# A change to a kernel

A Trainium2 kernel in raw Bass. Each change is traced through the code before it is run; then its result is given, and at the end why.

## The inputs

From the reference program:

~~~python
kernel_name = 'mk_xattn_ffn_d2_seqx_r4_8812b3'
~~~

The reference program's inputs, by name, type and shape:

~~~text
x: float32 [4, 512, 512]
ctx_1024: float32 [4, 512, 256]
L0_xattn_in_proj_w: float32 [512, 256]
L0_xattn_conv_w: float32 [512, 4]
L0_xattn_conv_b: float32 [512]
L0_xattn_x_proj_w: float32 [48, 512]
L0_xattn_dt_proj_w: float32 [512, 16]
L0_xattn_dt_proj_b: float32 [512]
L0_xattn_A_log: float32 [512, 16]
L0_xattn_D: float32 [512]
L0_ffn_router_w: float32 [512, 8]
L0_ffn_gate_w: float32 [8, 512, 512]
L0_ffn_up_w: float32 [8, 512, 512]
L0_ffn_down_w: float32 [8, 512, 512]
L0_ffn_shared_gate_w: float32 [512, 512]
L0_ffn_shared_up_w: float32 [512, 512]
L0_ffn_shared_down_w: float32 [512, 512]
L1_xattn_in_proj_w: float32 [512, 256]
L1_xattn_conv_w: float32 [512, 1, 4]
L1_xattn_conv_b: float32 [512]
L1_xattn_x_proj_w: float32 [48, 512]
L1_xattn_dt_proj_w: float32 [512, 16]
L1_xattn_dt_proj_b: float32 [512]
L1_xattn_A_log: float32 [512, 16]
L1_xattn_D: float32 [512]
L1_ffn_gate_w: float32 [8, 512]
L1_ffn_shared_gate_w: float32 [1, 512]
L1_ffn_shared_gate_up_w: float32 [2816, 512]
L1_ffn_shared_down_w: float32 [512, 1408]
L1_ffn_w13: float32 [8, 704, 512]
L1_ffn_w2: float32 [8, 512, 352]
~~~

## The kernel

This version passes the check below. Parts that the changes do not touch are left out, as marked.

~~~python
from contextlib import ExitStack
import concourse.bass as bass
from concourse import mybir
F32 = mybir.dt.float32
I32 = mybir.dt.int32
U32 = mybir.dt.uint32
ALU = mybir.AluOpType
ACT = mybir.ActivationFunctionType
AX = mybir.AxisListType.X
P = 128
B, L, D = 4, 512, 512
T = B * L // P
NJ = D // P
DC = 256 // P
NS, NR, NTAP = 16, 16, 4
E = 8
DK = D // P
FS = 1408
SUB, FSUB = 4, FS // 4
NCHUNK = FS // P
# ... lines 21 to 23 left out
        self.F = (512, 352)[k]
        self.choices = (1, 2)[k]
        self.chunks = [(f, min(P, self.F - f)) for f in range(0, self.F, P)]
# ... lines 27 to 29 left out
        self.NL = (E, E + 1)[k]
def at_least(eng, sem, n):
    if not (isinstance(n, int) and n <= 0):
        eng.wait_ge(sem, n)
def in_pairs(eng, n, body):
    body(0, 0)
    body(1, 1)
    with eng.Fori(1, n // 2 - 1) as i:
        body(i * 2, 0)
        body(i * 2 + 1, 1)
    body(n - 2, 0)
    body(n - 1, 1)
# ... lines 42 to 46 left out
class Chain:
    def __init__(self, eng, sem, per=0, turn=0, base=0):
        self.eng, self.sem, self.n, self.turn, self.per, self.base = eng, sem, 0, turn, per, base
# ... lines 50 to 55 left out
def program(nc, x, ctxT, mix, moe0, moe1, out):
    ctx = ExitStack()
    with ctx:
        def sb(name, shape, dt=F32):
            return ctx.enter_context(nc.sbuf_tensor(name, shape, dt))
        held = []
        def sem(name):
            held.append(nc.alloc_semaphore(name=name))
            return held[-1]
        def clear_semaphores():
            nc.all_engine_barrier()
            nc.clear_and_free_semaphores(held)
            nc.all_engine_barrier()
            held.clear()
        def dram(name, shape, dt=F32):
            return nc.dram_tensor(name, shape, dt, kind="Internal").ap()
        X = sb("X", [P, T, D])
        Y = sb("Y", [P, T, L])
        big = sb("big", [P, DK * 2 * FS + NCHUNK * D])
# ... lines 75 to 79 left out
        W = sb("W", [P, 12 * 512])
# ... lines 81 to 85 left out
        zb = [W[:, 512 * i:512 * (i + 1)] for i in range(2)]
        zth = [W[:, 1024 + 512 * i:1024 + 512 * (i + 1)] for i in range(2)]
        vb = [W[:, 2048 + 512 * i:2048 + 512 * (i + 1)] for i in range(4)]
        dtwT = sb("dtwT", [P, D])
        xds = sb("xds", [P, B, L])
        cw = sb("cw", [P, NJ, NTAP])
        cbias = sb("cbias", [P, NJ])
# ... lines 93 to 99 stand in the diff
        du = [wk(2), wk(3)]
        dBu = [wk(4), wk(5)]
# ... lines 102 to 108 stand in the diff
        zero = wk(0)
        slot = sb("slot", [P, 2, T], I32)
        wgt = sb("wgt", [P, 3, T])
        eid = sb("eid", [1, 40], I32)
        bank = [ctx.enter_context(nc.psum_tensor(f"bank{i}", [P, 512], F32)) for i in range(8)]
        bc_d = dram("bc_d", [2 * B, 32, L])
        sh_d = dram("sh_d", [T, P, D])
        moes = [Moe(0), Moe(1)]
# ... lines 117 to 119 left out
        def stage_setup():
            s_x, s_z, s_c, s_zero = sem("x_in"), sem("const_set"), sem("const_done"), sem("zeroed")
            with nc.Block() as block:
                @block.sync
                def _(sp):
                    sp.dma_start(X[:, :, :], x.rearrange("(t p) d -> p t d", p=P)).then_inc(s_x, 16)
                    sp.wait_ge(s_z, 2)
                    for k in range(2):
                        n = moes[k].tiles
                        sp.dma_start(xs_d[k].rearrange("(t p) d -> p t d", p=P),
                                     zero.unsqueeze(1).broadcast_to([P, n, D])).then_inc(s_zero, 16)
                    sp.wait_ge(s_x, 16)
                    sp.wait_ge(s_zero, 32)
                @block.gpsimd
                def _(pool):
                    nc.gpsimd.memset(ident[:, :], 0.0).then_inc(s_z, 1)
# ... lines 136 to 141 stand in the diff
                    pool.wait_ge(s_c, 1)
        def stage_proj(k):
            m = mix[k]
            n = f"p{k}_"
            w_in, ctx_in = sem(n + "weights_in"), sem(n + "ctx_in")
            xp_done, xpad_done, conv_done = sem(n + "xp_done"), sem(n + "xpad_done"), sem(n + "conv_done")
            th_done, u_done, xd_done, xds_done = sem(n + "th_done"), sem(n + "u_done"), sem(n + "xd_done"), sem(n + "xds_done")
            bc_out, chain, expa, pad0 = sem(n + "bc_out"), sem(n + "chain"), sem(n + "exp_a"), sem(n + "pad0")
            XP, XD = [bank[0], bank[1]], bank[2]
            with nc.Block() as block:
                @block.sync
                def _(sp):
                    sp.dma_start(winT, m["in_proj"].rearrange("(c p) e -> p c e", p=P)).then_inc(w_in, 16)
                    sp.dma_start(cx, ctxT.rearrange("b (c p) l -> p b c l", p=P)).then_inc(ctx_in, 16)
                    sp.dma_start(xprT, m["x_proj"].rearrange("(j p) r -> p j r", p=P)).then_inc(w_in, 16)
                    sp.wait_ge(pad0, 4)
                    sp.dma_start(dtwT[0:NR, :], m["dt_proj"]).then_inc(w_in, 16)
                    sp.dma_start(cw[:, :, :], m["conv_w"].rearrange("(j p) w -> p j w", p=P)).then_inc(w_in, 16)
# ... lines 160 to 168 left out
                def _(pe):
# ... lines 170 to 177 left out
                    def batch(b):
                        for j in range(NJ):
                            at_least(pe, xpad_done, b * NJ + j - 1)
                            for c in range(DC):
                                last = nc.tensor.matmul(XP[j % 2][:, :], winT[:, c, j * P:(j + 1) * P], cx[:, b, c, :],
# ... lines 183 to 189 left out
                def _(pool):
                    nc.gpsimd.memset(dtwT[:, :], 0.0).then_inc(pad0, 1)
                    nc.gpsimd.memset(xds[:, :, :], 0.0).then_inc(pad0, 1)
# ... lines 193 to 212 left out
                def _(dve):
# ... lines 214 to 222 left out
                    def batch(b):
# ... lines 224 to 228 left out
                        for j in range(NJ):
# ... lines 230 to 233 left out
                            for w in range(1, NTAP):
                                ins = nc.vector.scalar_tensor_tensor(cv[j % 2], xpad[j % 2][:, w:w + L], cw[:, j, w:w + 1],
# ... lines 236 to 238 left out
                            ins.then_inc(conv_done, 1)
# ... lines 240 to 244 left out
        def scan_stage(k, side, pair):
            n = f"s{k}_"
            B_in, C_in = [sem(n + f"B_in{c}") for c in range(4)], [sem(n + f"C_in{c}") for c in range(4)]
            dt_done, pre_read, t_done, sp_l = sem(n + "dt_done"), sem(n + "dt_read"), sem(n + "exp_done"), sem(n + "log_done")
            poly_done, delta_done, du_done = sem(n + "poly_done"), sem(n + "delta_done"), sem(n + "du_done")
            dA_done, dBu_done, scan_done, hC_done = sem(n + "dA_done"), sem(n + "dBu_done"), sem(n + "scan_done"), sem(n + "hC_done")
            sum_done, y_done, picked, tmp_done = sem(n + "sum_done"), sem(n + "y_done"), sem(n + "picked"), sem(n + "tmp_done")
            H, YS = bank[0:4], bank[4]
# ... lines 253 to 258 stand in the diff
                    if ring[(v - d) % sums] == ring[v]:
                        return d
            def nxt(b, j):
                if isinstance(b, int) and b * NJ + j == B * NJ - 1:
                    return None
                return (b, j + 1) if j < NJ - 1 else (b + 1, 0)
            def loads(sp):
                def chunk(b, c):
                    src = bc_d[b + k * B]
                    sp.dma_start(Bb[:, 4 * c:4 * c + 4, :], src[4 * c:4 * c + 4, :].partition_broadcast(P)).then_inc(B_in[c], 16)
                    sp.dma_start(Cb[:, 4 * c:4 * c + 4, :], src[NS + 4 * c:NS + 4 * c + 4, :].partition_broadcast(P)).then_inc(C_in[c], 16)
# ... lines 270 to 314 left out
            def scalar(act):
# ... lines 316 to 335 left out
                def batch(b):
                    for j in range(NJ):
                        for i in range(NS):
# ... lines 339 to 342 left out
                            nc.scalar.activation(H[i % 4][:, :], delta[j % 2], ACT.Exp,
                                                 scale=An[:, j, i:i + 1]).then_inc(dA_done, 1)
                            if y_at + 3 <= i <= y_at + 5 and nxt(b, j):
                                prep(*nxt(b, j), i - y_at - 3)
                            side.step("act", act, b, j * NS + i)
                in_batches(act, batch)
                side.after("act", act)
            def pool_du(pool, b, j):
                g = b * NJ + j
                pool.wait_ge(delta_done, g + 1)
# ... lines 353 to 358 stand in the diff
                            s = b * 64 + j * 16 + i
                            if j == 0 and i % 4 == 0:
# ... lines 361 to 366 stand in the diff
                                pool_du(pool, *nxt(b, j))
                            side.step("pool", pool, b, j * NS + i)
                in_batches(pool, batch)
                side.after("pool", pool)
            def dve_poly(dve, b, j):
                dve.wait_ge(sp_l, b * NJ + j + 1)
                nc.vector.scalar_tensor_tensor(poly, poly, 13.0 / 16.0, expo, ALU.add, ALU.mult).then_inc(poly_done, 1)
            def dve_pick(j):
                nc.vector.copy_predicated(logp, du[j % 2].bitcast(U32), poly).then_inc(picked, 1)
            def dve_delta(dve, b, j):
                dve.wait_ge(picked, b * NJ + j + 1)
                nc.vector.tensor_tensor(delta[j % 2], logp, delta[j % 2], ALU.add).then_inc(delta_done, 1)
            def dve_hC(dve, b, j, i):
# ... lines 380 to 384 left out
                if i % per == 0:
                    at_least(dve, sum_done, g * sums + v - before(v) + 1)
                    nc.vector.tensor_tensor(hC[ring[v]], H[i % 4][:, :], Cb[:, i, :], ALU.mult).then_inc(hC_done, 1)
                else:
                    at_least(dve, hC_done, s - 1)
                    nc.vector.tensor_tensor(hC[2], H[i % 4][:, :], Cb[:, i, :], ALU.mult).then_inc(tmp_done, 1)
                    dve.wait_ge(tmp_done, g * sums + v + 1)
                    dve.wait_ge(hC_done, s)
                    nc.vector.tensor_tensor(hC[ring[v]], hC[ring[v]], hC[2], ALU.add).then_inc(hC_done, 1)
            def dve_y(dve, b, j):
                g = b * NJ + j
                dve.wait_ge(sum_done, (g + 1) * sums)
                nc.vector.scalar_tensor_tensor(Y[:, g, :], Y[:, g, :], dsk[:, j:j + 1], YS[:, :],
                                               ALU.mult, ALU.add).then_inc(y_done, 1)
            def vector(dve):
                dve_poly(dve, 0, 0)
# ... lines 401 to 412 stand in the diff
                            dve.wait_ge(dBu_done, s + 1)
                            nc.vector.tensor_tensor_scan(H[i % 4][:, :], H[i % 4][:, :], dBu[i % 2], 0.0,
                                                         ALU.mult, ALU.add).then_inc(scan_done, 1)
                            if i:
                                dve_hC(dve, b, j, i - 1)
                            elif not start:
                                dve_hC(dve, *last_group, NS - 1)
                            if i == y_at and not (isinstance(b, int) and b * NJ + j == 0):
# ... lines 421 to 438 left out
        def stage_stats(name):
            chain, ve, sd, rs = sem(name + "chain"), sem(name + "var_eps"), sem(name + "sqrt"), sem(name + "rstd")
# ... lines 441 to 453 left out
                def _(act):
                    act.wait_ge(ve, 1)
                    nc.scalar.activation(rstdx[:, :, 0], rstd[:, :, 0], ACT.Sqrt).then_inc(sd, 1)
        def stage_gate(k):
            n = f"g{k}_"
            z_done, th_done, g_done, v_done = sem(n + "z_done"), sem(n + "th_done"), sem(n + "g_done"), sem(n + "v_done")
            tr_done, x_done = sem(n + "tr_done"), sem(n + "x_done")
            with nc.Block() as block:
# ... lines 462 to 482 left out
                def _(act):
                    def batch(b):
                        for j in range(NJ):
                            t = b * NJ + j
                            act.wait_ge(z_done, t + 1)
                            at_least(act, g_done, t - 1)
                            nc.scalar.activation(zth[j % 2], zb[j % 2], ACT.Tanh).then_inc(th_done, 1)
                    in_batches(act, batch)
                @block.tensor
                def _(pe):
                    def batch(b):
                        pe.wait_ge(v_done, (b + 1) * NJ)
                        for i in range(NJ):
                            t = b * NJ + i
                            at_least(pe, x_done, t - 1)
                            for j in range(NJ):
                                last = nc.tensor.transpose(bank[i % 2][:, j * P:(j + 1) * P], vb[j][:, i * P:(i + 1) * P], ident[:, :])
                            last.then_inc(tr_done, 1)
                    in_batches(pe, batch)
        xn = [wk(0), wk(1)]
        xT = [wk(2), wk(3)]
# ... lines 504 to 511 stand in the diff
            if k == 0:
                return [W[:, 2048 * i:2048 * (i + 1)].rearrange("p (c f) -> p c f", c=DK) for i in range(3)]
            R = W if q == 0 else Y[:, :, :].rearrange("p t l -> p (t l)")
            gu = R[:, 0:DK * 2 * F].rearrange("p (c f) -> p c f", c=DK)
            dn = R[:, DK * 2 * F:DK * 2 * F + 3 * D].rearrange("p (c n) -> p c n", c=3)
            return [gu[:, :, 0:F], gu[:, :, F:2 * F], dn]
        def expert_sems(n):
            names = ("xn_done xtr_done xT_done g_done u_done s_done h_done htr_done hT_done d_done yo_done "
                     "y_out lg_done lg_read chain").split()
            return {a: sem(n + a) for a in names}
        def pe_transpose_x(pe, S, t, q, xn_step=1):
            pe.wait_ge(S["xn_done"], (t + 1) * xn_step) if xn_step == 1 else pe.wait_ge(S["xn_in"][q], (t - q) * 8 + 16)
            at_least(pe, S["xT_done"], t)
            for c in range(DK):
                last = nc.tensor.transpose(TX[:, c * P:(c + 1) * P], xn[q][:, c * P:(c + 1) * P], ident[:, :])
            last.then_inc(S["xtr_done"], 1)
        def pe_logits(pe, S, t, q, NL):
            at_least(pe, S["lg_read"], t)
            for c in range(DK):
                last = nc.tensor.matmul(LGB[:, 0:NL], xT[q][:, c * P:(c + 1) * P], rw[:, c * NL:(c + 1) * NL],
                                        start=c == 0, stop=c == DK - 1)
            last.then_inc(S["lg_done"], 1)
        def act_copy_xT(act, S, t, q):
            act.wait_ge(S["xtr_done"], t + 1)
            at_least(act, S["u_done"], t - 1)
            nc.scalar.copy(xT[q], TX[:, :]).then_inc(S["xT_done"], 1)
        def act_tanh(act, S, t, q, F):
            act.wait_ge(S["g_done"], t + 1)
            at_least(act, S["htr_done"], t - 1)
            nc.scalar.activation(sg[q][:, 0:F], G_[q][:, 0:F], ACT.Tanh, scale=0.5).then_inc(S["s_done"], 1)
        def dve_h(dve, S, t, q, F):
            dve.wait_ge(S["s_done"], t + 1)
            nc.vector.scalar_tensor_tensor(sg[q][:, 0:F], sg[q][:, 0:F], 1.0, G_[q][:, 0:F], ALU.add,
                                           ALU.mult).then_inc(S["chain"], 1)
            dve.wait_ge(S["chain"], t + 1)
            dve.wait_ge(S["u_done"], t + 1)
            nc.vector.scalar_tensor_tensor(sg[q][:, 0:F], sg[q][:, 0:F], 0.5, U_[q][:, 0:F], ALU.mult,
                                           ALU.mult).then_inc(S["h_done"], 1)
        def pe_gate_up(pe, S, t, q, w, F):
            pe.wait_ge(S["xT_done"], t + 1)
            at_least(pe, S["h_done"], t - 1)
            for dst, wm, done in ((G_[q], w[0], "g_done"), (U_[q], w[1], "u_done")):
                if "w_in" in S:
                    pe.wait_ge(*S["w_in"](t, q, done))
                for c in range(DK):
                    last = nc.tensor.matmul(dst[:, 0:F], xT[q][:, c * P:(c + 1) * P], wm[:, c, :],
                                            start=c == 0, stop=c == DK - 1)
                last.then_inc(S[done], 1)
        def pe_down(pe, S, t, q, w, chunks):
            pe.wait_ge(S["h_done"], t + 1)
            at_least(pe, S["hT_done"], t)
            for c, (f0, fn) in enumerate(chunks):
                last = nc.tensor.transpose(TH[0:fn, c * P:(c + 1) * P], sg[q][:, f0:f0 + fn], ident[:, :])
# ... lines 565 to 569 left out
            for c, (f0, fn) in enumerate(chunks):
                last = nc.tensor.matmul(YD[:, :], hT[q][0:fn, c * P:(c + 1) * P], w[2][0:fn, c, :],
                                        start=c == 0, stop=c == len(chunks) - 1)
            last.then_inc(S["d_done"], 1)
        def act_copy_hT(act, S, t, q, chunks):
            act.wait_ge(S["htr_done"], t + 1)
# ... lines 576 to 578 left out
            ins = nc.scalar.copy(hT[q][:, 0:n], TH[:, 0:n])
            if len(full) < len(chunks):
                fn = chunks[-1][1]
                ins.then_inc(S["hT_part"], 1)
                ins = nc.scalar.copy(hT[q][0:fn, n:n + P], TH[0:fn, n:n + P])
                act.wait_ge(S["hT_part"], t + 1)
            ins.then_inc(S["hT_done"], 1)
        def act_copy_y(act, S, t, q):
            act.wait_ge(S["d_done"], t + 1)
            at_least(act, S["y_out"][q], (t - q) * 8)
            nc.scalar.copy(yo[q], YD[:, :]).then_inc(S["yo_done"], 1)
        def is_last(t, n):
# ... lines 591 to 661 stand in the diff
            w_in = sem("f1_weights_in")
            NL = E + 1
            yf = Y[:, :, :].rearrange("p t l -> p (t l)")
            hF = [yf[:, FS * q:FS * (q + 1)] for q in range(2)]
            hFT = [yf[:, FS * (2 + q):FS * (3 + q)] for q in range(2)]
            parts = [(0, 4), (4, 4), (8, 3)]
            with nc.Block() as block:
                @block.sync
                def _(sp):
                    sp.dma_start(rw[:, 0:DK * NL].rearrange("p (c e) -> p c e", c=DK), w["router"].rearrange("(c p) e -> p c e", p=P)).then_inc(w_in, 16)
                    sp.dma_start(sgu, w["shared_gate_up"].rearrange("(c p) f -> p c f", p=P)).then_inc(w_in, 16)
                    sp.dma_start(sdw, w["shared_down"].rearrange("(c p) n -> p c n", p=P)).then_inc(w_in, 16)
                    def body(t, q):
                        sp.wait_ge(S["yo_done"], t + 1)
                        sp.dma_start(sh_d[t], yo[q]).then_inc(S["y_out"][q], 16)
# ... lines 677 to 680 left out
                def _(dve):
                    def norm(t, q):
                        at_least(dve, S["xtr_done"], t - 1)
                        nc.vector.tensor_scalar(xn[q], X[:, t, :], mv[:, t, 0:1], rstd[:, t, 0:1],
                                                ALU.subtract, ALU.mult).then_inc(S["xn_done"], 1)
                    def body(t, q):
# ... lines 687 to 701 left out
                        nc.vector.tensor_copy(lg[:, t, 0:NL], LGB[:, 0:NL]).then_inc(S["lg_read"], 1)
# ... lines 703 to 705 left out
                    def copy_xT(t, q):
                        act.wait_ge(S["xtr_done"], t + 1)
                        at_least(act, S["lg_done"], t - 1)
                        nc.scalar.copy(xT[q], TX[:, :]).then_inc(S["xT_done"], 1)
# ... lines 710 to 772 left out
        def stage_route(k):
            M = moes[k]
# ... lines 775 to 800 left out
                def _(pool):
                    nc.gpsimd.iota(revi, pattern=[[0, T], [-1, E]], base=E, channel_multiplier=0).then_inc(io, 1)
                    nc.gpsimd.memset(ones, 1.0).then_inc(io, 1)
                    nc.gpsimd.memset(below, 1.0).then_inc(io, 1)
                    pool.wait_ge(io, 3)
                    nc.gpsimd.affine_select(out=below, in_=below, compare_op=ALU.is_gt, fill=0.0,
                                            base=0, pattern=[[1, P]], channel_multiplier=-1).then_inc(io, 1)
                    nc.gpsimd.iota(tili, pattern=[[1, NT], [0, E]], base=0, channel_multiplier=0).then_inc(io, 1)
                @block.tensor
                def _(pe):
                    pe.wait_ge(io, 5)
                    pe.wait_ge(pfx, 1)
                    nc.tensor.matmul(bank[0][:, 0:TE], below, ohs, start=True, stop=True)
                    nc.tensor.matmul(bank[1][:, 0:TE], ones, ohs, start=True, stop=True).then_inc(pfx, 1)
                @block.scalar
                def _(act):
                    act.wait_ge(ex, 1)
                    nc.scalar.activation(exb, exb, ACT.Exp).then_inc(ex, 1)
# ... lines 819 to 890 left out
            xn_done, sc_out, ex, ex2 = sem(n + "xn_done"), [sem(n + f"scattered{q}") for q in range(2)], sem(n + "exp"), sem(n + "sig")
# ... lines 892 to 895 left out
                    def body(t, q):
                        at_least(dve, sc_out[q], (t - q) * 8 * NC)
                        nc.vector.tensor_scalar(xn[q], X[:, t, :], mv[:, t, 0:1], scale[:, t, 0:1],
                                                ALU.subtract, ALU.mult).then_inc(xn_done, 1)
# ... lines 900 to 908 left out
                    def _(act):
                        nc.scalar.activation(wgt[:, 2, :], lg[:, :, E], ACT.Exp, scale=-1.0).then_inc(ex, 1)
# ... lines 911 to 921 left out
        def stage_experts(k, w):
            M = moes[k]
            N, F, chunks, NB = M.tiles, M.F, M.chunks, M.sets
            S = expert_sems(f"e{k}_")
            S["y_out"] = [sem(f"e{k}_y_out{q}") for q in range(2)]
# ... lines 927 to 938 left out
            with nc.Block() as block:
# ... lines 940 to 947 left out
                        sp.dma_start(WS[q][0], w["gate"][e].rearrange("(c p) f -> p c f", p=P)).then_inc(wsem["g"][q % NB], 16)
# ... lines 949 to 961 left out
                def _(pool):
                    def body(t, q):
                        pool.wait_ge(S["yo_done"], t + 1)
                        pool.dma_start(ys_v[t], yo[q]).then_inc(S["y_out"][q], 16)
                    in_pairs(pool, N, body)
                    for q in range(2):
                        pool.wait_ge(S["y_out"][q], 8 * N)
                @block.vector
                def _(dve):
                    in_pairs(dve, N, lambda t, q: dve_h(dve, S, t, q, F))
                @block.scalar
                def _(act):
                    def body(t, q):
# ... lines 975 to 987 left out
                def _(pe):
                    def body(t, q):
# ... lines 990 to 993 left out
                        pe_gate_up(pe, S, t, q, WS[q], F)
                        if not is_first(t):
                            pe_down(pe, S, t - 1, 1 - q, WS[1 - q], chunks)
                        if is_last(t, N):
                            pe_down(pe, S, t, q, WS[q], chunks)
                    in_pairs(pe, N, body)
        class Nothing:
            def before(self, name, eng):
# ... lines 1002 to 1009 stand in the diff
                self.per = self.N // B
                assert self.per * B == self.N and self.per % 2 == 0
                names = "xT_done xtr_done g_done s_done h1_done u_done h_done htr_done hT_done d_done yo_done y_out g_in u_in d_in"
                self.S = {a: sem(f"e{k}_" + a) for a in names.split()}
                self.x_in = [sem(f"e{k}_x_in{q}") for q in range(2)]
                self.xs = xs_d[k].rearrange("(t p) d -> t p d", p=P)
# ... lines 1016 to 1020 left out
            def step(self, name, eng, b, n):
                steps = NJ * NS
                for p in range(n * self.per * self.PIECES // steps, (n + 1) * self.per * self.PIECES // steps):
                    f = p // self.PIECES
                    {"sp": self.sync, "pe": self.tensor, "act": self.scalar, "dve": self.vector,
                     "pool": self.nothing}[name](eng, b * self.per + f, f % 2, p % self.PIECES)
            def nothing(self, eng, t, q, m):
                pass
            def before(self, name, eng):
# ... lines 1030 to 1038 left out
            def after(self, name, eng):
                for t in (self.N, self.N + 1):
                    for m in range(self.PIECES):
                        {"sp": self.sync, "pe": self.tensor, "act": self.scalar, "dve": self.vector,
                         "pool": self.nothing}[name](eng, t, t % 2, m)
                if name == "sp":
                    eng.wait_ge(self.S["y_out"], 16 * self.N)
# ... lines 1046 to 1053 left out
            def sync(self, sp, t, q, m):
                S, N = self.S, self.N
# ... lines 1056 to 1073 left out
            def tensor(self, pe, t, q, m):
                S, N = self.S, self.N
# ... lines 1076 to 1108 left out
            def copy_xT(self, act, t, q):
                act.wait_ge(self.S["xtr_done"], t + 1)
                at_least(act, self.S["u_done"], t - 1)
                nc.scalar.copy(self.xT[q], self.TB[:, :]).then_inc(self.S["xT_done"], 1)
            def scalar(self, act, t, q, m):
                S, N = self.S, self.N
# ... lines 1115 to 1128 left out
            def vector(self, dve, t, q, m):
                S, N = self.S, self.N
                if m == 9 and self.has(t, 0, N):
                    dve.wait_ge(S["s_done"], t + 1)
                    nc.vector.scalar_tensor_tensor(self.sg, self.sg, 1.0, self.G[:, :], ALU.add, ALU.mult).then_inc(S["h1_done"], 1)
# ... lines 1134 to 1136 left out
                    nc.vector.scalar_tensor_tensor(self.sg, self.sg, 0.5, self.U[:, :], ALU.mult, ALU.mult).then_inc(S["h_done"], 1)
        def stage_combine(k):
# ... lines 1139 to 1142 left out
            x_done, ch, o_out = sem(n + "x_done"), sem(n + "chain"), sem(n + "out")
            buf = [[W[:, 512 * (3 * q + i):512 * (3 * q + i + 1)] for i in range(3)] for q in range(2)]
            o_v = out.rearrange("(t p) d -> t p d", p=P)
            with nc.Block() as block:
# ... lines 1147 to 1159 left out
                def _(pool):
                    for t in range(T):
                        at_least(pool, x_done, t - 1)
                        for c in range(NC):
                            nc.gpsimd.indirect_dma_start(
                                out=buf[t % 2][1 + c], out_offset=None, in_=ys_d[k][:, :],
                                in_offset=bass.IndirectOffsetOnAxis(ap=slot[:, c, t:t + 1].bitcast(U32), axis=0)).then_inc(ga_in[t % 2], 16)
                @block.vector
                def _(dve):
                    link = Chain(dve, ch)
                    for t in range(T):
# ... lines 1171 to 1173 left out
                        if k == 0:
                            link(nc.vector.tensor_tensor(xt, xt, buf[q][0], ALU.add))
                            dve.wait_ge(ga_in[q], (t // 2 + 1) * 16)
                            nc.vector.tensor_tensor(xt, xt, buf[q][1], ALU.add).then_inc(x_done, 1)
                        else:
                            link(nc.vector.scalar_tensor_tensor(xt, buf[q][0], wgt[:, 2, t:t + 1], xt, ALU.mult, ALU.add))
                            dve.wait_ge(ga_in[q], (t // 2 + 1) * 32)
                            link(nc.vector.scalar_tensor_tensor(xt, buf[q][1], wgt[:, 0, t:t + 1], xt, ALU.mult, ALU.add))
# ... lines 1182 to 1192 stand in the diff
        stage_proj(1)
        scan_stage(1, Experts(0, moe0), pair=True)
        clear_semaphores()
        stage_combine(0)
        stage_stats("m1_")
        stage_gate(1)
        stage_stats("n1_")
        stage_shared1(moe1)
        clear_semaphores()
# ... lines 1202 to 1205 left out
        clear_semaphores()
def kernel(**inputs):
# ... lines 1208 to 1235 left out
    moe0 = {
# ... lines 1237 to 1242 left out
    F = w13.shape[2] // 2
# ... lines 1244 to 1254 left out
~~~

## The check

Each version is built for the chip and then run in the instruction-level simulator with its race detector on. The run must end, and the outputs must be finite and agree with the reference within bounds. A version can fail by a data race, a semaphore race, a deadlock, NaN or inf, wrong values, a read of memory that it has not written, or a refusal by the build. The simulator fills memory that was never written with NaN and refuses most reads of bytes that still belong to an earlier tile.

## Change 1, to the kernel above

~~~diff
--- before.py
+++ after.py
@@ -93,7 +93,7 @@
         dtb = sb("dtb", [P, NJ])
         dsk = sb("dsk", [P, NJ])
         An = sb("An", [P, NJ, NS])
-        work = sb("work", [P, 19 * 512])
+        work = sb("work", [P, 20 * 512])
         def wk(i):
             return work[:, 512 * i:512 * (i + 1)]
         delta = [wk(0), wk(1)]
@@ -102,7 +102,10 @@
         hC = [wk(6 + i) for i in range(3)]
         expo, logp, poly = wk(9), wk(10), wk(11)
         mv = sb("mv", [P, T, 2])
-        bst = wk(0)[:, 0:12].rearrange("p (q s) -> p q s", q=2)
+        bst = sb("bst", [P, 2, 6])
+        mvr = sb("mvr", [P, NJ, 2])
+        ve = sb("ve", [P, NJ])
+        powers = sb("powers", [P, 2])
         rstd = sb("rstd", [P, T, 1])
         rstdx = sb("rstdx", [P, T, 1])
         ident = sb("ident", [P, P])
@@ -136,6 +139,8 @@
                     nc.gpsimd.memset(zero, 0.0).then_inc(s_z, 1)
                     nc.gpsimd.memset(pbias[:, 0:1], -0.75 * 3.0 ** -0.5)
                     nc.gpsimd.memset(pbias[:, 1:2], 2.0 ** -7)
+                    nc.gpsimd.memset(powers[:, 0:1], 1e-5)
+                    nc.gpsimd.memset(powers[:, 1:2], -0.5)
                     pool.wait_ge(s_z, 2)
                     nc.gpsimd.affine_select(out=ident[:, :], in_=ident[:, :], compare_op=ALU.not_equal, fill=1.0,
                                             base=0, pattern=[[-1, P]], channel_multiplier=1).then_inc(s_c, 1)
@@ -253,6 +258,7 @@
             per = 2 if pair else 1
             sums = NS // per
             y_at = 2 if pair else 1
+            side.y_done = y_done
             ring = [i % 2 for i in range(sums)] if pair else [i % 3 for i in range(NS - 1)] + [1]
             def before(v):
                 for d in range(1, sums + 1):
@@ -353,6 +359,7 @@
                 nc.gpsimd.tensor_tensor(du[j % 2], delta[j % 2], Y[:, g, :], ALU.mult).then_inc(du_done, 1)
             def gpsimd(pool):
                 pool_du(pool, 0, 0)
+                side.before("pool", pool)
                 def batch(b):
                     for j in range(NJ):
                         for i in range(NS):
@@ -361,6 +368,7 @@
                                 pool.wait_ge(B_in[i // 4], (b + 1) * 16)
                             if i == 0:
                                 pool.wait_ge(du_done, b * NJ + j + 1)
+                            side.ahead("pool", pool, b, j * NS + i)
                             at_least(pool, scan_done, s - 1)
                             nc.gpsimd.tensor_tensor(dBu[i % 2], du[j % 2], Bb[:, i, :], ALU.mult).then_inc(dBu_done, 1)
                             if nxt(b, j) and i == 14:
@@ -401,12 +409,14 @@
                 dve.wait_ge(poly_done, 1)
                 dve_pick(0)
                 dve_delta(dve, 0, 0)
+                side.before("dve", dve)
                 def batch(b):
                     for j in range(NJ):
                         for i in range(NS):
                             s = b * 64 + j * 16 + i
                             start = isinstance(b, int) and s == 0
                             last_group = (b, j - 1) if j else (b - 1, NJ - 1)
+                            side.ahead("dve", dve, b, j * NS + i)
                             if i == 11 and nxt(b, j):
                                 dve.wait_ge(poly_done, b * NJ + j + 2)
                             dve.wait_ge(dA_done, s + 1)
@@ -504,8 +514,8 @@
         sg = [wk(4), wk(5)]
         hT = [wk(6), wk(7)]
         yo = [wk(8), xds[:, 0, :]]
-        lg = xds[:, 1, 0:T * (E + 1)].rearrange("p (t e) -> p t e", t=T)
-        rw = xds[:, 1, T * (E + 1):(T + DK) * (E + 1)]
+        lg = sb("lg", [P, T, E + 1])
+        rw = sb("rw", [P, DK * (E + 1)])
         G_, U_, TX, TH, YD, LGB = [bank[0], bank[2]], [bank[1], bank[3]], bank[4], bank[5], bank[6], bank[7]
         def wset(k, q):
             F = moes[k].F
@@ -591,71 +601,6 @@
             return isinstance(t, int) and t == n - 1
         def is_first(t):
             return isinstance(t, int) and t == 0
-        def stage_shared0(w):
-            S = expert_sems("f0_")
-            S["y_out"] = [sem(f"f0_y_out{q}") for q in range(2)]
-            w_in = sem("f0_weights_in")
-            W0 = wset(0, 0)
-            F, chunks, NL = 512, moes[0].chunks, E
-            with nc.Block() as block:
-                @block.sync
-                def _(sp):
-                    sp.dma_start(rw[:, 0:DK * NL].rearrange("p (c e) -> p c e", c=DK), w["router"].rearrange("(c p) e -> p c e", p=P)).then_inc(w_in, 16)
-                    for i, name in enumerate(("shared_gate", "shared_up", "shared_down")):
-                        sp.dma_start(W0[i], w[name].rearrange("(c p) f -> p c f", p=P)).then_inc(w_in, 16)
-                    def body(t, q):
-                        sp.wait_ge(S["yo_done"], t + 1)
-                        sp.dma_start(sh_d[t], yo[q]).then_inc(S["y_out"][q], 16)
-                    in_pairs(sp, T, body)
-                    for q in range(2):
-                        sp.wait_ge(S["y_out"][q], 8 * T)
-                @block.vector
-                def _(dve):
-                    def norm(t, q):
-                        at_least(dve, S["xtr_done"], t - 1)
-                        nc.vector.tensor_scalar(xn[q], X[:, t, :], mv[:, t, 0:1], rstd[:, t, 0:1],
-                                                ALU.subtract, ALU.mult).then_inc(S["xn_done"], 1)
-                    def body(t, q):
-                        if is_first(t):
-                            norm(0, 0)
-                            norm(1, 1)
-                        if not (isinstance(t, int) and t >= T - 2):
-                            norm(t + 2, q)
-                        dve.wait_ge(S["lg_done"], t + 1)
-                        nc.vector.tensor_copy(lg[:, t, 0:NL], LGB[:, 0:NL]).then_inc(S["lg_read"], 1)
-                        dve_h(dve, S, t, q, F)
-                    in_pairs(dve, T, body)
-                @block.scalar
-                def _(act):
-                    def body(t, q):
-                        if is_first(t):
-                            act_copy_xT(act, S, 0, 0)
-                        if not is_last(t, T):
-                            act_copy_xT(act, S, t + 1, 1 - q)
-                        act_tanh(act, S, t, q, F)
-                        if not is_first(t):
-                            act_copy_hT(act, S, t - 1, 1 - q, chunks)
-                            act_copy_y(act, S, t - 1, 1 - q)
-                        if is_last(t, T):
-                            act_copy_hT(act, S, t, q, chunks)
-                            act_copy_y(act, S, t, q)
-                    in_pairs(act, T, body)
-                @block.tensor
-                def _(pe):
-                    pe.wait_ge(w_in, 64)
-                    def body(t, q):
-                        if is_first(t):
-                            pe_transpose_x(pe, S, 0, 0)
-                        if not is_last(t, T):
-                            pe_transpose_x(pe, S, t + 1, 1 - q)
-                        pe.wait_ge(S["xT_done"], t + 1)
-                        pe_logits(pe, S, t, q, NL)
-                        pe_gate_up(pe, S, t, q, W0, F)
-                        if not is_first(t):
-                            pe_down(pe, S, t - 1, 1 - q, W0, chunks)
-                        if is_last(t, T):
-                            pe_down(pe, S, t, q, W0, chunks)
-                    in_pairs(pe, T, body)
         def stage_shared1(w):
             S = expert_sems("f1_")
             S["y_out"] = [sem(f"f1_y_out{q}") for q in range(2)]
@@ -1002,8 +947,243 @@
                 pass
             def step(self, name, eng, b, n):
                 pass
-            after = before
-        class Experts:
+            ahead, after = step, before
+        class Shared(Nothing):
+            START, FRAME, PIECES = 15, 14, 64
+            ADD, ROUND = (8, 9, 11, 12), (7, 8, 10, 11)
+            def __init__(self, w):
+                self.w = w
+                made_by = {"dve": "z_done zg_done v_done x_done st_done mv_done xn_done h1_done h_done lg_read",
+                           "act": "zt_done xT_done s_done hT_done yo_done",
+                           "pe": "vtr_done xtr_done g_done u_done lg_done htr_done d_done",
+                           "pool": "ve_done rstd_done", "sp": "y_out"}
+                self.made_by = {e: v.split() for e, v in made_by.items()}
+                self.S = {a: sem("sh_" + a) for v in self.made_by.values() for a in v}
+                self.w_in = sem("sh_weights_in")
+                self.W0 = wset(0, 0)
+                self.G, self.U, self.TB = bank[5], bank[6], bank[7]
+                self.xn, self.xT, self.sg, self.hT = wk(12), [wk(13), wk(14)], wk(15), wk(16)
+                self.zth, self.yo = self.xn, self.sg
+                self.v = [wk(17), wk(18), wk(19), big[:, 2 * NS * L:2 * NS * L + 512]]
+            def past(self, eng, name, n):
+                eng.wait_ge(self.S[name], n + 1)
+            def before(self, name, eng):
+                for a in self.made_by[name]:
+                    eng.sem_inc(self.S[a], 1)
+                if name == "sp":
+                    eng.dma_start(rw[:, 0:DK * E].rearrange("p (c e) -> p c e", c=DK),
+                                  self.w["router"].rearrange("(c p) e -> p c e", p=P)).then_inc(self.w_in, 16)
+                    for i, m in enumerate(("shared_gate", "shared_up", "shared_down")):
+                        eng.dma_start(self.W0[i], self.w[m].rearrange("(c p) f -> p c f", p=P)).then_inc(self.w_in, 16)
+            def pieces(self, n):
+                span = NJ * NS - self.START
+                k = n - self.START
+                return [divmod(p, self.FRAME) for p in range(k * self.PIECES // span, (k + 1) * self.PIECES // span)] if k >= 0 else []
+            def step(self, name, eng, b, n):
+                last = isinstance(b, int) and b == B
+                if not last or n < NS:
+                    self.gate(name, eng, b, *divmod(n, NS))
+                if isinstance(b, int) and b == 0:
+                    return
+                t0 = b * NJ - NJ
+                run = {"sp": self.sync, "pe": self.tensor, "act": self.scalar, "dve": self.vector, "pool": self.gpsimd}[name]
+                run(eng, b, t0, n, [])
+                run(eng, b, t0, None, self.pieces(n))
+            def ahead(self, name, eng, b, n):
+                if isinstance(b, int) and b == 0:
+                    return
+                t0 = b * NJ - NJ
+                at = self.pieces(n)
+                if name == "dve":
+                    if n == self.ADD[0] + 1:
+                        self.past(eng, "x_done", t0 + 1)
+                    if n == self.ADD[0] + 2:
+                        self.past(eng, "st_done", t0 + 1)
+                    for r, m in at:
+                        if m == 2 and r < NJ - 1:
+                            self.past(eng, "st_done", t0 + r + 2)
+                        if m == 1 and r:
+                            self.past(eng, "lg_done", t0 + r)
+                if name == "pool":
+                    if n == self.ADD[0] + 4:
+                        self.past(eng, "ve_done", t0 + 1)
+                    for r, m in at:
+                        if m == 4 and r < NJ - 1:
+                            self.past(eng, "ve_done", t0 + r + 2)
+            def after(self, name, eng):
+                for n in range(NJ * NS):
+                    self.ahead(name, eng, B, n)
+                    self.step(name, eng, B, n)
+                if name == "sp":
+                    self.past(eng, "y_out", 16 * T)
+            def gate(self, name, eng, b, j, i):
+                first = isinstance(b, int) and b == 0
+                if first and j == 0:
+                    return
+                g, v = b * NJ + (j - 1), self.v[(j - 1) % NJ]
+                i -= 3 if j else 0
+                if name == "dve" and i == 2:
+                    self.past(eng, "vtr_done", b * NJ if j else b * NJ - NJ)
+                    nc.vector.tensor_scalar(v, X[:, g, :], mv[:, g, 0:1], rstdx[:, g, 0:1],
+                                            ALU.subtract, ALU.mult).then_inc(self.S["z_done"], 1)
+                if name == "act" and i == 5:
+                    self.past(eng, "z_done", g + 1)
+                    self.past(eng, "zg_done", g)
+                    if not first:
+                        self.past(eng, "xtr_done", b * NJ - NJ + (j + 1 if j else 0))
+                    nc.scalar.activation(self.zth, v, ACT.Tanh).then_inc(self.S["zt_done"], 1)
+                if name == "dve" and i == 5:
+                    self.past(eng, "zt_done", g + 1)
+                    nc.vector.scalar_tensor_tensor(v, self.zth, 1.0, v, ALU.add, ALU.mult).then_inc(self.S["zg_done"], 1)
+                if name == "dve" and i == 6:
+                    eng.wait_ge(self.y_done, g + 1)
+                    self.past(eng, "zg_done", g + 1)
+                    nc.vector.tensor_tensor(v, v, Y[:, g, :], ALU.mult).then_inc(self.S["v_done"], 1)
+            def bn(self, r, X_t):
+                nc.vector.bn_stats(bst[:, r % 2, :], X_t).then_inc(self.S["st_done"], 1)
+            def vector(self, dve, b, t0, n, at):
+                S, past = self.S, self.past
+                banks = [self.G, self.U, self.TB, self.G]
+                for r in range(NJ):
+                    if n == self.ADD[r]:
+                        past(dve, "vtr_done", t0 + r + 1)
+                        nc.vector.tensor_tensor(X[:, t0 + r, :], X[:, t0 + r, :], banks[r][:, :], ALU.add).then_inc(S["x_done"], 1)
+                if n == self.ADD[0] + 1:
+                    self.bn(0, X[:, t0, :])
+                if n == self.ADD[0] + 2:
+                    nc.vector.bn_aggr(mvr[:, 0, :], bst[:, 0, :]).then_inc(S["mv_done"], 1)
+                if n == self.ADD[0] + 5:
+                    self.norm(dve, b, t0, 0)
+                for r, m in at:
+                    if r < NJ - 1:
+                        if m == 0:
+                            self.bn(r + 1, X[:, t0 + (r + 1), :])
+                        if m == 2:
+                            nc.vector.bn_aggr(mvr[:, r + 1, :], bst[:, (r + 1) % 2, :]).then_inc(S["mv_done"], 1)
+                        if m == 5:
+                            self.norm(dve, b, t0, r + 1)
+                    if r < NJ:
+                        if m == 9:
+                            past(dve, "s_done", t0 + r + 1)
+                            nc.vector.scalar_tensor_tensor(self.sg, self.sg, 1.0, self.G[:, :], ALU.add, ALU.mult).then_inc(S["h1_done"], 1)
+                        if m == 11:
+                            past(dve, "h1_done", t0 + r + 1)
+                            past(dve, "u_done", t0 + r + 1)
+                            nc.vector.scalar_tensor_tensor(self.sg, self.sg, 0.5, self.U[:, :], ALU.mult, ALU.mult).then_inc(S["h_done"], 1)
+                    if m == 1 and r:
+                        nc.vector.tensor_copy(lg[:, t0 + (r - 1), 0:E], self.G[:, 0:E]).then_inc(S["lg_read"], 1)
+            def norm(self, dve, b, t0, r):
+                self.past(dve, "rstd_done", t0 + r + 1)
+                self.past(dve, "zg_done", b * NJ + max(r - 1, 0))
+                nc.vector.tensor_scalar(self.xn, X[:, t0 + r, :], mvr[:, r, 0:1], rstd[:, t0 + r, 0:1],
+                                        ALU.subtract, ALU.mult).then_inc(self.S["xn_done"], 1)
+            def gpsimd(self, pool, b, t0, n, at):
+                def root(r, second):
+                    if not second:
+                        self.past(pool, "mv_done", t0 + r + 1)
+                        nc.gpsimd.tensor_tensor(ve[:, r:r + 1], mvr[:, r, 1:2], powers[:, 0:1], ALU.add).then_inc(self.S["ve_done"], 1)
+                    else:
+                        nc.gpsimd.tensor_copy(mv[:, t0 + r, 0:1], mvr[:, r, 0:1])
+                        nc.gpsimd.tensor_tensor(rstd[:, t0 + r, 0:1], ve[:, r:r + 1], powers[:, 1:2], ALU.pow).then_inc(self.S["rstd_done"], 1)
+                if n in (self.ADD[0] + 3, self.ADD[0] + 4):
+                    root(0, n == self.ADD[0] + 4)
+                for r, m in at:
+                    if r < NJ - 1 and m in (2, 4):
+                        root(r + 1, m == 4)
+            def transpose(self, dst, src, done):
+                for c in range(DK):
+                    last = nc.tensor.transpose(dst[:, c * P:(c + 1) * P], src[:, c * P:(c + 1) * P], ident[:, :])
+                last.then_inc(self.S[done], 1)
+            def product(self, dst, at, w, c, done):
+                ins = nc.tensor.matmul(dst[:, :], at[:, c * P:(c + 1) * P], w[:, c, :], start=c == 0, stop=c == DK - 1)
+                if c == DK - 1:
+                    ins.then_inc(self.S[done], 1)
+            def tensor(self, pe, b, t0, n, at):
+                S, past = self.S, self.past
+                for r, (dst, free, count) in enumerate(((self.G, "lg_read", 0), (self.U, "hT_done", 0),
+                                                        (self.TB, "yo_done", 0), (self.G, "x_done", 1))):
+                    if n == self.ROUND[r]:
+                        if r == 0:
+                            past(pe, "v_done", b * NJ)
+                        past(pe, free, t0 + count)
+                        for j in range(NJ):
+                            last = nc.tensor.transpose(dst[:, j * P:(j + 1) * P], self.v[j][:, r * P:(r + 1) * P], ident[:, :])
+                        last.then_inc(S["vtr_done"], 1)
+                if n == self.START - 1:
+                    past(pe, "xn_done", t0 + 1)
+                    past(pe, "x_done", t0 + NJ)
+                    self.transpose(self.TB, self.xn, "xtr_done")
+                for r, m in at:
+                    if m == 0 and r:
+                        past(pe, "h_done", t0 + r)
+                        self.transpose(self.U, self.sg, "htr_done")
+                    if r < NJ:
+                        if m == 1:
+                            pe.wait_ge(self.w_in, 64)
+                            past(pe, "xT_done", t0 + r + 1)
+                        if m == 1 and r:
+                            past(pe, "lg_read", t0 + r)
+                        if 1 <= m <= 4:
+                            self.product(self.G, self.xT[r % 2], self.W0[0], m - 1, "g_done")
+                        if m == 6 and r:
+                            past(pe, "hT_done", t0 + r)
+                        if 6 <= m <= 9:
+                            self.product(self.U, self.xT[r % 2], self.W0[1], m - 6, "u_done")
+                        if m == 11:
+                            past(pe, "h1_done", t0 + r + 1)
+                            for c in range(DK):
+                                last = nc.tensor.matmul(self.G[:, 0:E], self.xT[r % 2][:, c * P:(c + 1) * P],
+                                                        rw[:, c * E:(c + 1) * E], start=c == 0, stop=c == DK - 1)
+                            last.then_inc(S["lg_done"], 1)
+                    if m == 6 and r < NJ - 1:
+                        past(pe, "xn_done", t0 + r + 2)
+                        if r > 1:
+                            past(pe, "yo_done", t0 + r - 1)
+                        self.transpose(self.TB, self.xn, "xtr_done")
+                    d0 = 10 if r < NJ else 4
+                    if d0 <= m < d0 + DK and r:
+                        if m == d0:
+                            past(pe, "hT_done", t0 + r)
+                            past(pe, "xT_done", t0 + min(r + 2, NJ))
+                            past(pe, "yo_done", t0 + r - 1)
+                        self.product(self.TB, self.hT, self.W0[2], m - d0, "d_done")
+            def scalar(self, act, b, t0, n, at):
+                S, past = self.S, self.past
+                def copy_xT(r):
+                    past(act, "xtr_done", t0 + r + 1)
+                    past(act, "lg_done", t0 + max(r - 1, 0))
+                    nc.scalar.copy(self.xT[r % 2], self.TB[:, :]).then_inc(S["xT_done"], 1)
+                def copy_y(r):
+                    past(act, "d_done", t0 + r + 1)
+                    past(act, "htr_done", t0 + min(r + 2, NJ))
+                    nc.scalar.copy(self.yo, self.TB[:, :]).then_inc(S["yo_done"], 1)
+                if n == self.START + 1:
+                    copy_xT(0)
+                for r, m in at:
+                    if m == 3 and 2 <= r < NJ:
+                        copy_y(r - 2)
+                    if (m == 5 if r < NJ else m == 2) and r:
+                        past(act, "htr_done", t0 + r)
+                        past(act, "d_done", t0 + r - 1)
+                        nc.scalar.copy(self.hT, self.U[:, :]).then_inc(S["hT_done"], 1)
+                    if m == 8 and r < NJ:
+                        past(act, "g_done", t0 + r + 1)
+                        past(act, "htr_done", t0 + r)
+                        act.wait_ge(S["y_out"], (t0 + max(r - 1, 0)) * 16 + 1)
+                        nc.scalar.activation(self.sg, self.G[:, :], ACT.Tanh, scale=0.5).then_inc(S["s_done"], 1)
+                    if m == 10 and r < NJ - 1:
+                        copy_xT(r + 1)
+                    if r == NJ and m == 1:
+                        copy_y(NJ - 2)
+                    if r == NJ and m == 7:
+                        act.wait_ge(S["y_out"], (t0 + NJ - 1) * 16 + 1)
+                        copy_y(NJ - 1)
+            def sync(self, sp, b, t0, n, at):
+                for r, m in at:
+                    for tile in ([r - 2] if m == 5 and 2 <= r else []) + ([NJ - 1] if r == NJ and m == 7 else []):
+                        self.past(sp, "yo_done", t0 + tile + 1)
+                        sp.dma_start(sh_d[t0 + tile], self.yo).then_inc(self.S["y_out"], 16)
+        class Experts(Nothing):
             PIECES = 14
             def __init__(self, k, w):
                 self.k, self.w, self.N = k, w, moes[k].tiles
@@ -1182,11 +1362,10 @@
                             nc.vector.scalar_tensor_tensor(xt, buf[q][2], wgt[:, 1, t:t + 1], xt, ALU.mult, ALU.add).then_inc(x_done, 1)
         stage_setup()
         stage_proj(0)
-        scan_stage(0, Nothing(), pair=False)
         stage_stats("m0_")
-        stage_gate(0)
-        stage_stats("n0_")
-        stage_shared0(moe0)
+        clear_semaphores()
+        scan_stage(0, Shared(moe0), pair=False)
+        clear_semaphores()
         stage_route(0)
         stage_scatter(0)
         clear_semaphores()
~~~

### Trace

1. The hunks in order:
   - `work` grows from 19 to 20 slots.
   - `bst` leaves `wk(0)`; `mvr`, `ve` and `powers` are new.
   - Setup memsets `powers`.
   - `scan_stage` stores `side.y_done`, and calls `side.before` and `side.ahead` on Pool and Vector.
   - `lg` and `rw` leave `xds` for tensors of their own.
   - `stage_shared0` is removed.
   - `Nothing` gains `ahead`, and `Experts` now inherits from it.
   - `Shared` is new: banks 5 to 7, `wk(12)` to `wk(19)`, the last 512 floats of `big`, W as weights, and 26 semaphores.
   - The order becomes stats, clear, scan with `Shared`, clear, route.

2. Space in bytes.
   - Large tensors: X 32768, Y 32768, `big` 16896*4 = 67584, W 24576, `dtwT` 2048, `xds` 8192, `work` 40960. The sum is 208896.
   - Printed small tensors, with `lg` 576, `rw` 144 and `ident` 512, come to about 2450.
   - The total is near 211350 against about 208 KiB. It fits on the printed lines; lines 75 to 79 and 81 to 85 are left out.

3. New operands. `powers` is written by Pool memsets in setup, before the end of that block. `big[:, 2*NS*L:...]` is floats 16384 to 16895, exactly the tail of `big`. Pool touches only `mvr`, `ve`, `mv`, `rstd` and `powers`, all SBUF, so the ban on PSUM holds. Whether Pool takes `ALU.pow` in `tensor_tensor` the Trainium skill does not say.

4. Counting convention. `before` adds 1 to each semaphore and `past(n)` waits for n+1, so `past(n)` means n real increments. `y_out` starts at 1 and takes 16 per DMA. The Trainium skill's DMA page says that a DMA semaphore must be 0 at first use and be waited in multiples of 16. Is an intermediate value ambiguous here? Tanh of tile r waits `(t0+r-1)*16+1`, and the next `copy_y` follows it, so one DMA is in flight at a time and the offset is constant. The counts are consistent, though the page's rule is bent.

5. Piece times. 64 pieces run over 49 steps from n=15. Frames start at n=15, 26, 37, 47 and 58. `norm(0)` is at n=13, and `norm(1)`, `norm(2)`, `norm(3)` are at m=5 of r=0, 1, 2, that is n=19, 30, 41. The transposes of `xn` are at n=14, 20, 31, 41.

6. PSUM, middle batch b=1, t0=0.
   - Bank 5: round 3 waits `x_done` for t0+1; a gate product of frame r waits `lg_read` for t0+r; logits wait `h1_done`.
   - Bank 6: `htr` waits `h_done`; the up product waits `hT_done`.
   - Bank 7: the first `xn` transpose waits `x_done` for t0+4; down products wait `xT_done` and `yo_done`.
   - These close. Where the scan's own dt product lands is left out.

7. `v` reuse. For j>=1, z waits `vtr_done` for b*NJ, the transposes of the previous batch. For j=0 it waits for b*NJ-NJ, which covers the last reader of `self.v[3]`. Both close. The Y read waits `y_done` for g+1, produced at i=1 of the next group.

8. `xn` and `zth` are one buffer, `wk(12)`. `zth` at j=1, 2, 3 waits `xtr_done` for t0+2, t0+3, t0+4, so its writes follow the transposes. `norm` waits only:
   `self.past(dve, "rstd_done", t0 + r + 1)`
   `self.past(dve, "zg_done", b * NJ + max(r - 1, 0))`
   Does `norm(1)` wait until TensorE has read `xn` of tile 0? Its `zg_done` count is b*NJ, whose tanh waited only for `xtr_done` t0, not t0+1.

9. In batches 1 to 3 another chain covers it. ScalarE runs `copy_xT(0)` at n=16 after `past(act, "xtr_done", t0 + r + 1)`, then issues the exponentials of n=17 onward. Vector waits `dA_done` for s+1 at n=19 before `norm(1)`. TensorE's read therefore precedes the write, through ScalarE.

10. The tail has b=B=4, t0=12. For Vector `after` runs only `ahead` and `step`; no `dA_done` or `dBu_done` wait is met there.
    - Vector from n=13: `norm(0)` increments `xn_done`; `bn(1)`; `past(st_done, 14)`; `bn_aggr`; then `norm(1)` with `rstd_done` 14 and `zg_done` 16.
    - The `rstd_done` chain is Pool's add and pow after `mv_done`, which Vector itself made. No TensorE wait is in it.
    - TensorE: `past(xn_done, 13)`, `past(x_done, 16)`, then four transposes reading `wk(12)`.
    - The last TensorE count that Vector has seen is `vtr_done` 16, from before those transposes. Vector's next wait on TensorE is `lg_done` in frame 1, at n=27, after `norm(1)`.
    - `norm(1)` overwrites all 512 columns of `wk(12)` while nothing orders the transposes of tile 12 before it. This is an unordered write after read in SBUF. It may be harmless in time, since the statistics chain is slow, but the two accesses have no order.

11. The tail goes on to `norm(2)`, reached at m=5 of r=1. It calls `past("zg_done", 16+1)`, a wait for 18. `zg_done` has 1 from `before` plus one per gate tile. The tiles are g=0, 1, 2 in batch 0, 3 to 6, 7 to 10, 11 to 14, and g=15 in the tail, because `if not last or n < NS` admits only j=0. The total is 17. The wait for 18 can never be met, so Vector stops and all others follow. This is a certain hang, later than step 10 in Vector's order.

12. Remaining places. `bn(r+1)` reads X tiles added at n=9 to 12; the later `mv_done` and `rstd_done` round trip through Pool, or the scan chain, orders those adds. `copy_xT` waits `lg_done` for the older user of `xT`. `Experts.before` for Vector and Pool is left out. Clears stand between barriers.

13. Weighing. Two faults lie in the tail of scan 0: the unordered overwrite of `wk(12)` by `norm(1)`, and the unreachable `zg_done` count at `norm(2)`. Either rules out a pass. The overwrite comes first in Vector's program, and its missing order exists on every schedule, so a detector that follows semaphore order should report it before the hang. If the detector only saw overlap in time, the hang would be the result. The forecast is a data race, with deadlock close behind.

Verdict before the run: it fails with a data race (chance of passing: 3 in 100).

### Result

The version failed with a data race.

~~~text
RaceCondition: Single-core race (core 0)
WRITE(work) without proper synchronization with prior op READ(work) which is PE instruction #673, but this WRITE is only synchronized with PE instructions through #672.
Prior Instruction I-1807 :  PE Matmult wait:S[sh_x_done]>=17 out=[dt.float32@bank7_set:[[512, 128], [1, 128]]] in=[dt.float32@ident_set:[[128, 128], [1, 128]], dt.float32@work_set+6144:[[10240, 128], [1, 128]]] start_tensor_calc=True stop_tensor_calc=True is_transpose=True tile_size=(128, 128) tile_position=(0, 0) 
Current Instruction I-5525 : DVE TensorScalarPtr wait:S[sh_zg_done]>=17 out=[dt.float32@work_set+6144:[[10240, 128], [1, 512]]] in=[dt.float32@X_set+6656:[[8192, 128], [1, 512]], dt.float32@mvr_set+2:[[8, 128], [1, 1]], dt.float32@rstd_set+13:[[16, 128], [1, 1]]] op0=AluOpType.subtract reverse0=False op1=AluOpType.mult reverse1=False apply_transpose=False is_tensor_scalar_addr=False is_scalar_tensor_tensor=False is_tensor_tensor_scan=False negate_second_output=False  update:S[sh_xn_done]++1
~~~

## Trying a fix

Step 10: the write of tile 13 (`X_set+6656`) is `norm(1)` in the tail; `work_set+6144` is `wk(12)`, read by PE #673 under `sh_x_done` 17, while the `sh_zg_done` 17 covers none of that. Step 11's unreachable 18 needs mending too.

~~~diff
--- before.py
+++ after.py
@@ -1075,5 +1075,6 @@
             def norm(self, dve, b, t0, r):
                 self.past(dve, "rstd_done", t0 + r + 1)
-                self.past(dve, "zg_done", b * NJ + max(r - 1, 0))
+                self.past(dve, "xtr_done", t0 + r)
+                self.past(dve, "zg_done", b * NJ + (0 if isinstance(b, int) and b == B else max(r - 1, 0)))
                 nc.vector.tensor_scalar(self.xn, X[:, t0 + r, :], mvr[:, r, 0:1], rstd[:, t0 + r, 0:1],
                                         ALU.subtract, ALU.mult).then_inc(self.S["xn_done"], 1)
~~~

`xtr_done` at t0 + r puts every earlier read of `xn` before `norm(r)`. TensorE issues that transpose group before it needs `norm(r)`, so no cycle arises. In the tail `zg_done` now needs 17, the 1 from `before` plus 16 tiles. Earlier batches keep their counts. No space or semaphore is added. The remaining risk is a fault hidden behind this one, in the tail or in left-out lines such as the uses of W. Chance of passing: 82 in 100.

The patched version passed the check.

The run confirms the pair of changes: the race is gone and the tail drains, though the patched version was not run on a chip. The patch cures the fault. By the code, the `xtr_done` wait adds an order that the tail lacked and that batches 1 to 3 already had, so no overlap there is given up. Neither edited line was tested alone, so the hang at the old count rests on the recount.

## Why change 1 failed

The deciding rule, from the message and the code, is that a compute engine's write must be synchronised with every earlier read of its bytes by another engine. Before the change `stage_shared0` kept it with a wait on `xtr_done` in its own `norm`; in batches 1 to 3 the `dA_done` chain of step 9 did.

The second fault has its own rule: the count a wait asks for must be reached by the increments made before it and those that can still come while it waits.

On a chip the engines run unsynchronised, as the Trainium skill's overview says, so without the wait TensorE may still be reading `xn` of tile 12 when `norm(1)` writes it, though whether it would be is not settled; by the code the same version would also hang at `norm(2)` (not run).

The trace in hindsight. Steps 8 to 11 decided it, and the message bears out the race of step 10. A statement in step 10 is false: "Vector's next wait on TensorE is `lg_done` in frame 1, at n=27". `past(dve, "u_done", t0 + r + 1)` at m=11 of frame 0 comes first, at n=24; it still follows `norm(1)` at n=19, so the finding stands.

Step 11 recounts right: 1+16=17 against 18.

Step 4 gives the tanh wait as `(t0+r-1)*16+1`, which is false for r=0: there the code waits for `t0*16+1`, because of `max(r - 1, 0)`. The last `copy_y` of a batch has no tanh before it since the previous one, and is held by its own wait for `(t0 + NJ - 1) * 16 + 1`. One DMA in flight at a time still holds.

That the run reached the simulator settles the doubts on space and on `ALU.pow` in steps 2 and 3 for the builder. Steps 2, 6 and 12 leaned on left-out lines.

To carry over. When a drain loop reuses pipeline steps without the main loop's instructions, recheck every buffer reuse that was ordered only through those instructions' waits, and recount each wait against the increments made so far plus those that the tail can still make.
